# Reordering of the attention pair loop across PE, ACT, DVE and Pool, with the reciprocal refinement moved into the denominator's PSUM bank

A Trainium2 kernel in raw Bass, reviewed for correctness before it was run.

## The reference

~~~python
import numpy as np
import jax
import jax.numpy as jnp
def _softmax(x, axis=-1):
    return jax.nn.softmax(x, axis=axis)
def _gelu(x):
    return jax.nn.gelu(x, approximate=True)
def _silu(x):
    return jax.nn.silu(x)
def _sigmoid(x):
    return jax.nn.sigmoid(x)
def _layernorm(x, axis=-1, eps=1e-05):
    m = jnp.mean(x, axis=axis, keepdims=True)
    v = jnp.var(x, axis=axis, keepdims=True)
    return (x - m) / jnp.sqrt(v + eps)
def _scatter_add(tgt, idx, src, axis=0):
    return tgt.at[idx].add(src)
def _segment_sum(src, seg, n):
    return jax.ops.segment_sum(src, seg, n)
kernel_name = 'mk_prb_d1_jaxref_r8_8176f8'
def setup_inputs(seed: int=0):
    np.random.seed(seed)
    _w = jnp.asarray
    def _L0_attn_setup():
        import jax, jax.numpy as jnp
        import numpy as np
        B, S, D, H, DH = (4, 256, 128, 16, 64)
        SCALE = 1.0 / DH ** 0.5
        LN_EPS = 1e-05
        def _layer_norm(x, gamma, beta):
            mu = jnp.mean(x, axis=-1, keepdims=True)
            var = jnp.mean(jnp.square(x - mu), axis=-1, keepdims=True)
            return gamma * (x - mu) * jax.lax.rsqrt(var + LN_EPS) + beta
        key = jax.random.key(seed)
        ks = jax.random.split(key, 5)
        h = jax.random.normal(ks[0], (B, S, D), dtype=jnp.float32)
        Wq = SCALE * jax.random.normal(ks[1], (D, H * DH), dtype=jnp.float32)
        Wk = SCALE * jax.random.normal(ks[2], (D, H * DH), dtype=jnp.float32)
        Wv = SCALE * jax.random.normal(ks[3], (D, H * DH), dtype=jnp.float32)
        Wo = SCALE * jax.random.normal(ks[4], (H * DH, D), dtype=jnp.float32)
        gamma = jnp.ones((D,), dtype=jnp.float32)
        beta = jnp.zeros((D,), dtype=jnp.float32)
        return {'h': h, 'Wq': Wq, 'Wk': Wk, 'Wv': Wv, 'Wo': Wo, 'gamma': gamma, 'beta': beta}
    _L0_attn_in = _L0_attn_setup()
    def _L0_ffn_setup():
        import jax, jax.numpy as jnp
        import numpy as np
        D_MODEL, D_FF, N_EXPERTS, TOP_K = (128, 256, 8, 2)
        B, S = (2, 256)
        key = jax.random.key(seed)
        ks = jax.random.split(key, 6)
        sd = 1.0 / np.sqrt(D_MODEL)
        sf = 1.0 / np.sqrt(D_FF)
        return {'x': jax.random.normal(ks[0], (B, S, D_MODEL), jnp.float32), 'router_w': jax.random.normal(ks[1], (N_EXPERTS, D_MODEL), jnp.float32) * sd, 'gate_w': jax.random.normal(ks[2], (N_EXPERTS, D_MODEL, D_FF), jnp.float32) * sd, 'gate_b': jnp.zeros((N_EXPERTS, D_FF), jnp.float32), 'up_w': jax.random.normal(ks[3], (N_EXPERTS, D_MODEL, D_FF), jnp.float32) * sd, 'up_b': jnp.zeros((N_EXPERTS, D_FF), jnp.float32), 'down_w': jax.random.normal(ks[4], (N_EXPERTS, D_FF, D_MODEL), jnp.float32) * sf, 'down_b': jnp.zeros((N_EXPERTS, D_MODEL), jnp.float32)}
    _L0_ffn_in = _L0_ffn_setup()
    _d = {'L0_attn_h': _L0_attn_in['h'], 'L0_attn_Wq': _L0_attn_in['Wq'], 'L0_attn_Wk': _L0_attn_in['Wk'], 'L0_attn_Wv': _L0_attn_in['Wv'], 'L0_attn_Wo': _L0_attn_in['Wo'], 'L0_attn_gamma': _L0_attn_in['gamma'], 'L0_attn_beta': _L0_attn_in['beta'], 'L0_ffn_router_w': _L0_ffn_in['router_w'], 'L0_ffn_gate_w': _L0_ffn_in['gate_w'], 'L0_ffn_gate_b': _L0_ffn_in['gate_b'], 'L0_ffn_up_w': _L0_ffn_in['up_w'], 'L0_ffn_up_b': _L0_ffn_in['up_b'], 'L0_ffn_down_w': _L0_ffn_in['down_w'], 'L0_ffn_down_b': _L0_ffn_in['down_b']}
    _x0 = _d['L0_attn_h']
    _d['L0_attn_h'] = jax.random.normal(jax.random.fold_in(jax.random.key(seed), 1), (4, 512, 128), dtype=_x0.dtype)
    del _x0
    return _d
def reference(L0_attn_h, L0_attn_Wq, L0_attn_Wk, L0_attn_Wv, L0_attn_Wo, L0_attn_gamma, L0_attn_beta, L0_ffn_router_w, L0_ffn_gate_w, L0_ffn_gate_b, L0_ffn_up_w, L0_ffn_up_b, L0_ffn_down_w, L0_ffn_down_b):
    def _L0_attn_ref(h, Wq, Wk, Wv, Wo, gamma, beta):
        import jax, jax.numpy as jnp
        import numpy as np
        B, S, D, H, DH = (4, 256, 128, 16, 64)
        SCALE = 1.0 / DH ** 0.5
        LN_EPS = 1e-05
        def _layer_norm(x, gamma, beta):
            mu = jnp.mean(x, axis=-1, keepdims=True)
            var = jnp.mean(jnp.square(x - mu), axis=-1, keepdims=True)
            return gamma * (x - mu) * jax.lax.rsqrt(var + LN_EPS) + beta
        b, s, d = h.shape
        q = (h @ Wq).reshape(b, s, H, DH)
        k = (h @ Wk).reshape(b, s, H, DH)
        v = (h @ Wv).reshape(b, s, H, DH)
        scores = jnp.einsum('bind,bjnd->bijn', q, k) * SCALE
        probs = jax.nn.softmax(scores, axis=2)
        attn_vec = jnp.einsum('bijn,bjnd->bind', probs, v).reshape(b, s, H * DH)
        attn_out = attn_vec @ Wo
        return _layer_norm(h + attn_out, gamma, beta)
    def _L0_ffn_ref(x, router_w, gate_w, gate_b, up_w, up_b, down_w, down_b):
        import jax, jax.numpy as jnp
        import numpy as np
        D_MODEL, D_FF, N_EXPERTS, TOP_K = (128, 256, 8, 2)
        B, S = (2, 256)
        b, s, d = x.shape
        xf = x.reshape(b * s, d)
        n = xf.shape[0]
        router_logits = xf @ router_w.T
        probs = jax.nn.softmax(router_logits, axis=-1)
        topv, topi = jax.lax.top_k(probs, TOP_K)
        mask = jnp.zeros_like(probs).at[jnp.arange(n)[:, None], topi].set(1.0)
        probs = probs * mask
        probs = probs / (probs.sum(axis=-1, keepdims=True) + 1e-09)
        g = jnp.einsum('nd,edf->nef', xf, gate_w) + gate_b
        u = jnp.einsum('nd,edf->nef', xf, up_w) + up_b
        h = jax.nn.silu(g) * u
        expert_out = jnp.einsum('nef,efd->ned', h, down_w) + down_b
        y = jnp.einsum('ne,ned->nd', probs, expert_out)
        return y.reshape(b, s, d)
    x = L0_attn_h
    xn = _layernorm(x, axis=-1)
    x = x + _L0_attn_ref(xn, L0_attn_Wq, L0_attn_Wk, L0_attn_Wv, L0_attn_Wo, L0_attn_gamma, L0_attn_beta) + _L0_ffn_ref(xn, L0_ffn_router_w, L0_ffn_gate_w, L0_ffn_gate_b, L0_ffn_up_w, L0_ffn_up_b, L0_ffn_down_w, L0_ffn_down_b)
    return x
_drawn_inputs = setup_inputs
def setup_inputs(seed=0):
    import zlib
    import numpy as np
    out = dict(_drawn_inputs(seed))
    spreads = {'L0_attn_gamma': (1.0, 0.2),
     'L0_attn_beta': (0.0, 0.1),
     'L0_ffn_gate_b': (0.0, 0.339),
     'L0_ffn_up_b': (0.0, 0.336),
     'L0_ffn_down_b': (0.0, 0.1)}
    factors = {}
    for name, (base, spread) in spreads.items():
        noise = np.random.default_rng([zlib.crc32(name.encode()), seed]).standard_normal(out[name].shape)
        drawn = base * np.exp(spread * noise) if base else spread * noise
        out[name] = jnp.asarray(drawn.astype(out[name].dtype))
    for name, factor in factors.items():
        out[name] = (out[name] * factor).astype(out[name].dtype)
    return out
~~~

## The kernel before

This version passed the check below.

Parts that the change does not touch are left out, as marked.

~~~python
from contextlib import ExitStack
import concourse.bass as bass
from concourse import mybir
ALU = mybir.AluOpType
ACT = mybir.ActivationFunctionType
AX = mybir.AxisListType
F32 = mybir.dt.float32
F32R = mybir.dt.float32r
F16 = mybir.dt.float16
I32 = mybir.dt.int32
U32 = mybir.dt.uint32
P = 128
B, S, D = 4, 512, 128
T = B * S
NT = T // P
TB = S // P
DH = 64
NP = 8
E = 8
F = 256
NF = F // P
TILES = 39
GROUPS = 10
ROW = D + 2
HOST = 30
EPS = 1e-5
WARM = 12
FILL = 1
SCALE = DH ** -0.5
UP = 4096.0
def layer_kernel(nc: bass.Bass, x, wq, wk, wv, wo, gamma, beta, router_w,
# ... lines 32 to 34 left out
    with ExitStack() as ctx:
        def sb(name, shape, dt=F32):
            return ctx.enter_context(nc.sbuf_tensor(name, shape, dt))
        def sem(name):
            return ctx.enter_context(nc.semaphore(name))
# ... lines 40 to 97 left out
        hid = sums_16[:, 0, :, :].rearrange("p h s -> p (h s)").bitcast(F32).rearrange("p (a f) -> p a f", a=2)
        inv_den, guess = inverse[:, 0, :], inverse[:, 1, :]
        o_parts = (o_norm, guess)
        o_last = guess
        bias_part = inverse[0:16, :, :].rearrange("p a s -> p (a s)")[:, 0:2 * F + D].bitcast(F32R)
        rows = routed[0:E, 0, :, :].rearrange("p t e -> p (t e)")
# ... lines 104 to 126 left out
        xs = nc.dram_tensor("xs_sorted", (4 * GROUPS * P, ROW), F32).ap()
        ys = nc.dram_tensor("ys", (2 * T, D), F32).ap()
# ... lines 129 to 136 left out
        psum = ctx.enter_context(nc.psum_tensor("psum", [P, 8, 512], F32))
# ... lines 138 to 202 left out
        hi_ready = sem("hi_ready")
        lo_ready = sem("lo_ready")
        top_scores = sem("top_scores")
        top_ready = sem("top_ready")
        top_turned = sem("top_turned")
        shift_ready = sem("shift_ready")
        scores_ready = sem("scores_ready")
        probs_ready = sem("probs_ready")
        part_sums = sem("part_sums")
        sums_ready = sem("sums_ready")
        last_sums = sem("last_sums")
        pv_done = sem("pv_done")
        parts_made = sem("parts_made")
        sums_rounded = sem("sums_rounded")
        sums_split = sem("sums_split")
        den_ready = sem("den_ready")
        log_ready = sem("log_ready")
        guess_ready = sem("guess_ready")
        inv_ready = sem("inv_ready")
        o_ready = sem("o_ready")
        wo_ready = sem("wo_ready")
# ... lines 224 to 253 left out
        UNITS = NP * B
        LAST = UNITS - 1
        PAIRS = UNITS // 2
        END = PAIRS - 1
        FIRST = [(t, 0) for t in range(TB)] + [(0, 1)]
        FIRST_BANKS = (0, 1, 0, 1, turn_bank)
# ... lines 260 to 268 left out
        WHOLE = (0, 1, 2, 3)
        def splits(u):
            return sum(i not in WHOLE for i in range(u))
        def kq_bank(u):
            return {1: 2, 3: 0, 4: 4, 5: 0}.get(u, 4 * (u % 2))
# ... lines 274 to 280 left out
        def turned_at(u):
# ... lines 282 to 285 left out
            return turned[:, P * (u % 2):P * (u % 2) + P]
        def den_at(u):
            return 4 if u // 2 == END else den_bank
        def o_at(u):
            if u // 2 == END:
                return 5 + u % 2
            return 6 if u % 2 else 3
# ... lines 293 to 305 left out
        def _(pe):
# ... lines 307 to 353 left out
            def project(u):
# ... lines 355 to 360 left out
                for which, bank in ((1, kq_bank(u)), (0, kq_bank(u) + 1)):
                    if u == 1 and which == 0:
                        scores_for_max(0, 0)
                    o = psum[:, bank, :]
# ... lines 365 to 367 left out
            def scores_for_max(u, qt):
                kq = u % 4
                if qt == 0:
                    pe.wait_ge(hi_ready, 2 * u + 2)
                if qt >= 2 or u >= 4 and u % 2:
                    pe.wait_ge(top_ready, 4 * u + qt - 1)
                for h in range(2):
                    of = slice(DH * h, DH * h + DH)
                    mm = pe.matmul(psum[:, mx_bank(u, qt) + h, :], q_hi[of, kq, P * qt:P * qt + P], k_hi[of, kq, :],
                                   start=True, stop=True)
                mm.then_inc(top_scores, 1)
            def turn_max(u):
                pe.wait_ge(top_ready, 4 * u + 4)
                pe.matmul(turned_at(u), q_top[:, u % 2, :], ident_r[:, :], start=True, stop=True).then_inc(top_turned, 1)
            def turn_max_by_head(u):
                pe.wait_ge(top_ready, 4 * u + 4)
                for h in range(2):
                    of = slice(DH * h, DH * h + DH)
# ... lines 386 to 392 left out
                        pe.matmul(psum[:, sc_bank + 2 * (kt % 2) + h, :], of_k[of, kq, keys], of_q[of, kq, :],
                                  start=(n == 0), stop=False)
            def scores_shift(u, kt):
                for h in range(2):
                    of = slice(DH * h, DH * h + DH)
                    mm = pe.matmul(psum[:, sc_bank + 2 * (kt % 2) + h, :], ones_r[of, :], shift[of, u % 2, :],
                                   start=False, stop=True)
                mm.then_inc(scores_ready, 1)
            def values(u, kt):
                pair, par = u % NP, u % 2
                o = psum[:, o_at(u), :]
                for h in range(2):
                    at = P * pair + DH * h
                    mm = pe.matmul(o[DH * h:DH * h + DH, :], v_now[:, kt, at:at + DH],
                                   probs[:, par, kt, h, :], start=(kt == 0), stop=(kt == TB - 1))
                if kt == TB - 1:
                    mm.then_inc(pv_done, 1)
            def denominators(u):
                bank = den_at(u)
                if u >= 1:
                    pe.wait_ge(inv_ready, 2 * u - 1)
                if u in WHOLE:
                    pe.wait_ge(sums_ready, 2 * u + 2)
                    for h in range(2):
                        mm = pe.matmul(psum[DH * h:DH * h + DH, bank, :], ones[:, 0:DH], psums[:, u % 2, h, :],
                                       start=True, stop=True)
                else:
                    pe.wait_ge(sums_split, 2 * splits(u + 1))
                    for n in range(2):
                        for h in range(2):
                            mm = pe.matmul(psum[DH * h:DH * h + DH, bank, :], parts[:, :], sums_16[:, n, h, :],
                                           start=(n == 0), stop=(n == 1))
                mm.then_inc(den_ready, 1)
            def output_share(pair):
                if pair == 0:
                    pe.wait_ge(wo_loaded, 16)
                pe.wait_ge(added, pair)
                pe.wait_ge(o_ready, 2 * pair + 2)
                for t in range(TB):
                    for u in (2 * pair, 2 * pair + 1):
                        mm = pe.matmul(psum[:, share_bank, P * t:P * t + P], o_parts[u % 2][:, P * t:P * t + P],
                                       wo_sb[:, u % NP, :], start=(u % 2 == 0), stop=(u % 2 == 1))
                mm.then_inc(wo_ready, 1)
            def last_shares():
                pe.wait_ge(o_ready, LAST)
                for t in range(TB):
                    pe.matmul(psum[:, t, 0:D], o_norm[:, P * t:P * t + P], wo_sb[:, (LAST - 1) % NP, :],
                              start=True, stop=False)
                for t in range(TB):
                    if t % 2 == 0:
                        pe.wait_ge(o_ready, LAST + 1 + t // 2)
                    pe.matmul(psum[:, t, 0:D], o_last[:, P * t:P * t + P], wo_sb[:, LAST % NP, :],
                              start=False, stop=True).then_inc(wo_ready, 1)
            def first_pair():
                for kt in range(TB):
                    if kt == 0:
                        pe.wait_ge(lo_ready, 2)
                        pe.wait_ge(v_kept, TB)
                    if kt == 1:
                        pe.wait_ge(lo_ready, 4)
                    if kt >= 2:
                        pe.wait_ge(probs_ready, kt - 1)
# ... lines 455 to 465 left out
                turn_rows()
                turn_max(1)
                for kt in range(TB):
                    if kt == 0:
                        pe.wait_ge(lo_ready, 6)
                    if kt == 1:
                        pe.wait_ge(v_kept, len(FIRST) + 1)
# ... lines 473 to 481 left out
                project(3)
                pe.wait_ge(top_ready, 11)
                project(4)
                pe.wait_ge(probs_ready, 8)
                project_v(*slices(0)[1])
                project_v(*slices(0)[2])
                turn_max(2)
                route_logits(0, 7, 0)
                pe.wait_ge(lo_ready, 8)
                project(5)
                pe.wait_ge(v_kept, slices_before(1))
                denominators(0)
                values(0, 0)
                values(0, 1)
                pe.wait_ge(lo_ready, 10)
                scores_for_max(3, 0)
                pe.wait_ge(lo_ready, 12)
                scores_for_max(3, 1)
                values(0, 2)
                values(0, 3)
                scores_for_max(3, 2)
                scores_for_max(3, 3)
                pe.wait_ge(shift_ready, 3)
                for kt in range(TB):
                    values(1, kt)
                denominators(1)
                turn_max_by_head(3)
            def pair_scores(g):
                a = 2 * g
                for u in (a, a + 1):
                    for kt in range(TB):
                        if u == a and kt == 0:
                            pe.wait_ge(shift_ready, a + 2 if g > 1 else a + 1)
                            if g < END:
                                pe.wait_ge(lo_ready, 4 * g + 8)
                            if 2 <= g <= 4:
                                pe.wait_ge(xt_lo_ready, g - 1)
                            if g == 8:
                                pe.wait_ge(counts_kept, 2)
                            if g == 10:
                                pe.wait_ge(table_kept, 1)
                        if u == a and kt == 1:
                            pe.wait_ge(inv_ready, 4 * g - 1)
                        if u > a or kt >= 2:
                            pe.wait_ge(probs_ready, 4 * u + kt - 1)
                        scores(u, kt)
                        scores_shift(u, kt)
                        if g < END:
                            if u == a and kt == 0 and g == 1:
                                pe.wait_ge(logits_kept, 1)
                                pe.wait_ge(shift_ready, a + 2)
                            if u == a and kt == 1:
                                pe.wait_ge(o_ready, a)
                                if g >= 2:
                                    pe.wait_ge(added, g - 1)
                            scores_for_max(u + 2, kt)
            def pair_products(g):
                a, b = 2 * g, 2 * g + 1
                pe.wait_ge(probs_ready, 4 * b + 3)
                if g < END - 1:
                    project(a + 4)
                    pe.wait_ge(top_ready, 4 * b + 8 + 3)
                    project(b + 4)
                pe.wait_ge(probs_ready, 4 * b + 4)
                for t, half, bank in slices(g):
                    project_v(t, half, bank)
                if g < END:
                    if g < END - 1:
                        pe.wait_ge(lo_ready, 2 * a + 10)
                    turn_max(a + 2)
                    turn_max(b + 2)
                output_share(g - 1)
                if 2 <= g <= 4:
                    route_logits(g - 1, 6, 0)
                if g <= 3:
                    turn(g)
                if g == 7:
                    count_slots()
                if g == 9:
                    sum_table()
                if g == END - 1:
                    turn_group(0)
            def pair_values(g):
                a, b = 2 * g, 2 * g + 1
                pe.wait_ge(v_kept, slices_before(g + 1))
                if g == END:
                    pe.wait_ge(y_kept, TILES)
                denominators(a)
                for kt in range(TB):
                    values(a, kt)
                if 2 <= g <= 4:
                    pe.wait_ge(logits_kept, g)
                values(b, 0)
                denominators(b)
                for kt in range(1, TB):
                    values(b, kt)
            def count_slots():
                pe.wait_ge(slots_ready, 1)
                chosen = routed[:, 3, :, :].rearrange("p t e -> p (t e)")
                pe.matmul(psum[:, 1, 0:P], upper_ones[:, :], chosen, start=True, stop=True)
                pe.matmul(psum[:, 1, P:2 * P], ones[:, :], chosen, start=True, stop=True).then_inc(counted, 1)
            def sum_table():
                pe.wait_ge(table_ready, 1)
                pe.matmul(psum[0:1, 1, 0:4 * GROUPS], whose_r[:, :], sel_r[:, :], start=True, stop=True)\
                  .then_inc(table_summed, 1)
            def turn_group(g):
                pe.wait_ge(xs_loaded[g % 2], 16 * (g // 2) + 16)
                if g:
                    pe.wait_ge(xst_lo_ready, g)
                for k in range(4):
                    mm = pe.transpose(psum[:, in_bank, P * k:P * k + P], xs_in[:, g % 2, k, 0:D], ident[:, :])
                mm.then_inc(xs_turned, 1)
            def gate_up(i, e):
                g, o = i // 4, psum[:, gate_banks[i % 3], :]
                tok = slice(P * (i % 4), P * (i % 4) + P)
                if i % 4 == 0:
                    pe.wait_ge(xst_lo_ready, g + 1)
                if i == 0:
                    pe.wait_ge(biases_put, 32 * E)
                if i == 1:
                    pe.wait_ge(inv_ready, 2 * HOST - 1)
                if i == 2:
                    pe.wait_ge(added, END - 1)
                if i >= 3:
                    pe.wait_ge(hid_ready, i - 2)
                of_hi, of_lo = (w[:, bass.ds(e, 1), :].rearrange("p e f -> p (e f)") for w in (w_hi, w_lo))
                pe.matmul(o, xst_hi[:, g % 2, tok], of_hi, start=True, stop=False)
                pe.matmul(o, xst_hi[:, g % 2, tok], of_lo, start=False, stop=False)
                pe.matmul(o, xst_lo[:, g % 2, tok], of_hi, start=False, stop=True).then_inc(gate_ready, 1)
            def turn_hidden(i):
                pe.wait_ge(hid_ready, i + 1)
                if i == 0:
                    pe.wait_ge(o_ready, HOST - 1)
                if i >= 1:
                    pe.wait_ge(hid_kept, i)
                for c in range(NF):
                    mm = pe.transpose(psum[:, hid_bank, P * c:P * c + P], hid[:, i % 2, P * c:P * c + P], ident[:, :])
                mm.then_inc(hid_turned, 1)
            def down_bias(i):
                if i == 2:
                    pe.wait_ge(o_ready, HOST)
                if i >= 3:
                    pe.wait_ge(y_kept, i - 2)
# ... lines 625 to 634 left out
            def experts():
# ... lines 636 to 641 left out
                for i in range(TILES + 3):
# ... lines 643 to 645 left out
                    if i >= 3:
                        down_bias(i - 3)
                    if i % 4 == 1 and i // 4 + 1 < GROUPS:
                        turn_group(i // 4 + 1)
                    if 2 <= i <= TILES + 1:
# ... lines 651 to 666 left out
            for n, (t, half) in enumerate(FIRST):
                if n < 2:
                    pe.wait_ge(lo_ready, n + 1)
                elif n < TB:
                    pe.wait_ge(v_kept, n - 1)
                else:
                    turn_max(0)
                    pe.wait_ge(wv_split, 2)
                project_v(t, half, FIRST_BANKS[n])
# ... lines 676 to 678 left out
            for g in range(1, PAIRS):
                if g == END:
                    experts()
                    pe.wait_ge(hid_kept, TILES)
# ... lines 683 to 687 left out
        def _(act):
# ... lines 689 to 737 left out
            def upper(u):
                bank = kq_bank(u)
                act.wait_ge(qk_ready, 2 * u + 2)
                act.activation(kq_hi[:, u % 4, :, :], psum[:, bank:bank + 2, :], ACT.Copy).then_inc(hi_ready, 2)
            def round_sums(u, h):
                if u == len(WHOLE):
                    act.wait_ge(zeroed, 16 * GROUPS)
                if last(u):
                    act.wait_ge(last_sums, 3)
                else:
                    act.wait_ge(sums_ready, 2 * u + h + 1)
                act.wait_ge(den_ready, u)
                act.activation(sums_16[:, 0, h, :], psums[:, u % 2, h, :], ACT.Copy, scale=UP).then_inc(sums_rounded, 1)
            def guess_inverse(u):
                act.wait_ge(den_ready, u + 1)
                if u >= 1:
                    act.wait_ge(inv_ready, 2 * u)
                act.activation(guess[:, :], psum[:, den_at(u), :], ACT.Ln).then_inc(log_ready, 1)
                act.wait_ge(log_ready, u + 1)
                act.activation(guess[:, :], guess[:, :], ACT.Exp, scale=-1.0).then_inc(guess_ready, 1)
            def exponent(u, kt):
                act.wait_ge(scores_ready, 4 * u + kt + 1)
# ... lines 760 to 762 left out
            def exponents(u):
                if u >= 2:
                    act.wait_ge(sums_ready, 2 * u - 2)
                    act.wait_ge(pv_done, u - 1)
                for kt in range(TB):
                    if u == 1 and kt == TB - 1:
                        act.wait_ge(bias_split, 1)
                    exponent(u, kt)
# ... lines 771 to 776 left out
                upper(2)
                keep_slice(len(FIRST))
                keep_rows()
                exponents(1)
                inverse_root(1)
                upper(3)
                upper(4)
                keep_slice(len(FIRST) + 1)
                keep_slice(len(FIRST) + 2)
                upper(5)
                guess_inverse(0)
                norm(1)
                inverse_root(2)
                guess_inverse(1)
            def pair(g):
                a, b = 2 * g, 2 * g + 1
                exponents(a)
                exponents(b)
                if a not in WHOLE:
                    round_sums(a, 0)
                if g < END - 1:
                    upper(a + 4)
                if a not in WHOLE:
                    round_sums(a, 1)
                if g < END - 1:
                    upper(b + 4)
                for n in range(slices_before(g), slices_before(g + 1)):
                    keep_slice(n)
                if g == 5:
                    act.wait_ge(shifted, 1)
                    act.activation(routed[:, 2, :, :], routed[:, 0, :, :], ACT.Exp).then_inc(exp_ready, 1)
                if g == 7:
                    act.wait_ge(counted, 1)
                    act.activation(rank[:, :, :].rearrange("p t e -> p (t e)"), psum[:, 1, 0:P], ACT.Copy)\
                       .then_inc(counts_kept, 1)
                    act.activation(scan[:, 0, 8:, :].rearrange("p t e -> p (t e)"), psum[:, 1, P:2 * P], ACT.Copy)\
                       .then_inc(counts_kept, 1)
                if g == 9:
                    act.wait_ge(table_summed, 1)
                    act.activation(table[:, :], psum[0:1, 1, 0:4 * GROUPS], ACT.Copy).then_inc(table_kept, 1)
                if g <= 3:
                    copy_xt(g)
                if 2 <= g <= 5:
                    round_w(2 * g - 4)
                    round_w(2 * g - 3)
                guess_inverse(a)
                if b not in WHOLE:
                    round_sums(b, 0)
                    round_sums(b, 1)
                if g <= 2:
                    norm(g + 1)
                if g == 1:
                    inverse_root(3)
                if g == END - 1:
                    round_group(0)
                guess_inverse(b)
# ... lines 833 to 851 left out
            def experts():
                for i in range(TILES + 2):
                    if i < TILES:
                        silu(i)
                    if i >= 2:
                        keep_hidden(i - 2)
                    if i % 4 == 1 and i // 4 + 1 < GROUPS:
                        round_group(i // 4 + 1)
                act.preload_act_table_set("natural_log_exp_and_others")
# ... lines 861 to 875 left out
            for g in range(1, PAIRS):
                if g == END:
                    act.preload_act_table_set("silu_and_others")
                    experts()
# ... lines 880 to 882 left out
        def _(dve):
# ... lines 884 to 936 left out
            def lower_part(u, which):
                n = 1 - which
                hi, lo = kq_hi[:, u, n, :], kq_lo[:, u, n, :]
                dve.wait_ge(hi_ready, 2 * u + n + 1)
                dve.tensor_tensor(lo, psum[:, kq_bank(u) + n, :], hi.bitcast(F32), ALU.subtract).then_inc(lo_ready, 1)
            def lower(u):
                kq, bank = u % 4, kq_bank(u)
                dve.wait_ge(hi_ready, 2 * u + 2)
                dve.tensor_tensor(kq_lo[:, kq, :, :], psum[:, bank:bank + 2, :], kq_hi[:, kq, :, :].bitcast(F32),
                                  ALU.subtract).then_inc(lo_ready, 2)
            def maximum(u, qt):
                dve.wait_ge(top_scores, 4 * u + qt + 1)
                if qt == 0 and u >= 2:
                    dve.wait_ge(top_turned, u - 1)
                tops = q_top[:, u % 2, :].rearrange("p (h t) -> p h t", h=2)
                bank = mx_bank(u, qt)
                dve.tensor_reduce(tops[:, :, qt], psum[:, bank:bank + 2, :], AX.X, ALU.max).then_inc(top_ready, 1)
            def set_shift(u):
                dve.wait_ge(top_turned, u + 1)
                dve.tensor_tensor(shift[:, u % 2, :].rearrange("p (t q) -> p t q", t=TB),
                                  turned_at(u).unsqueeze(1).to_broadcast([P, TB, P]),
                                  pick[:, :].unsqueeze(2).to_broadcast([P, TB, P]), ALU.mult).then_inc(shift_ready, 1)
            def set_shifts(u):
                dve.wait_ge(top_turned, u + 2)
                both = turned.rearrange("p (a q) -> p a q", a=2).unsqueeze(2).to_broadcast([P, 2, TB, P])
                dve.tensor_tensor(shift[:, :, :].rearrange("p a (t q) -> p a t q", t=TB), both,
                                  pick[:, :].unsqueeze(1).unsqueeze(3).to_broadcast([P, 2, TB, P]), ALU.mult)\
                   .then_inc(shift_ready, 2)
            def invert(u):
                dve.wait_ge(guess_ready, u + 1)
                if u >= 1:
                    dve.wait_ge(o_ready, u)
                dve.tensor_tensor(inv_den[:, :], psum[:, den_at(u), :], guess[:, :], ALU.mult).then_inc(inv_ready, 1)
            def invert_more(u):
                dve.wait_ge(inv_ready, 2 * u + 1)
                dve.scalar_tensor_tensor(out=inv_den[:, :], in0=inv_den[:, :], scalar=2.0, in1=guess[:, :],
                                         op0=ALU.subtract, op1=ALU.mult).then_inc(inv_ready, 1)
            def lower_sums(u, h):
                dve.wait_ge(sums_rounded, 2 * splits(u) + h + 1)
                dve.scalar_tensor_tensor(out=sums_16[:, 1, h, :], in0=psums[:, u % 2, h, :], scalar=UP,
                                         in1=sums_16[:, 0, h, :], op0=ALU.mult, op1=ALU.subtract)\
                   .then_inc(sums_split, 1)
            def normalise(u):
                dve.wait_ge(pv_done, u + 1)
                dve.wait_ge(inv_ready, 2 * u + 2)
                if u >= 2:
                    dve.wait_ge(wo_ready, u // 2)
                dve.tensor_tensor(o_parts[u % 2][:, :], psum[:, o_at(u), :], inv_den[:, :], ALU.mult).then_inc(o_ready, 1)
            def sums_of_last():
                dve.wait_ge(probs_ready, 4 * LAST + 2)
                total, part = psums[:, LAST % 2, :, :], (probs[:, LAST % 2, kt, :, :] for kt in range(TB))
                dve.wait_ge(den_ready, LAST - 1)
                dve.tensor_tensor(total, next(part), next(part), ALU.add).then_inc(last_sums, 1)
                for n in range(2):
                    dve.wait_ge(probs_ready, 4 * LAST + 3 + n)
                    dve.wait_ge(last_sums, n + 1)
                    dve.tensor_tensor(total, total, next(part), ALU.add).then_inc(last_sums, 1)
            def first_pair():
                for qt in range(TB):
                    maximum(1, qt)
                lower(2)
                set_shift(1)
                keep_router_rest()
                variances(1)
                for qt in range(TB):
                    maximum(2, qt)
                lower(3)
                lower(4)
                set_shift(2)
                keep_logits(0, 7, 0)
# ... lines 1007 to 1012 left out
                normalise(0)
                maximum(3, 2)
                maximum(3, 3)
                set_shift(3)
                invert(1)
                invert_more(1)
            def pair(g):
                a, b = 2 * g, 2 * g + 1
                normalise(a - 1)
                if g == END:
                    experts()
                    sum_y(B - 1)
                    sums_of_last()
                    sum_y(B - 2)
                if g < END:
                    for u in (a + 2, b + 2):
                        for qt in range(TB):
                            maximum(u, qt)
                if a not in WHOLE:
                    lower_sums(a, 0)
                if g < END - 1:
                    lower(a + 4)
                if a not in WHOLE:
                    lower_sums(a, 1)
                if g < END - 1:
                    lower(b + 4)
                if g < END:
                    set_shifts(a + 2)
                add_share(g - 1)
                if 2 <= g <= 4:
                    keep_logits(g - 1, 6, 0)
                if g == 4:
                    dve.wait_ge(logits_kept, B)
                    dve.tensor_reduce(per_token[:, 0, :], prob[:, :, :], AX.X, ALU.max).then_inc(marked, 1)
                if g == 5:
                    mark(1, 3)
                if g == 6:
                    mark(3, 3)
                if g == 7:
                    dve.wait_ge(den_kept, 1)
                    dve.reciprocal(slot_cols[:, 0, :, 0], per_token[:, 2, :]).then_inc(weight_ready, 1)
                if g <= 3:
                    lower_xt(g)
                if b not in WHOLE:
                    lower_sums(b, 0)
                invert(a)
                if b not in WHOLE:
                    lower_sums(b, 1)
                invert_more(a)
                if g == 1:
                    variances(3)
                normalise(a)
                invert(b)
                invert_more(b)
                if g == END - 1:
                    lower_group(0)
                    keep_weights(0)
                for n, first in enumerate((7, 9, 12)):
                    if g == first:
                        base_variances(n, 0)
                        base_variances(n, 1)
                    if g == first + 1:
                        base_variances(n, 2)
                if g == 5:
                    mark(2, 1)
            def mark(n, row):
                dve.wait_ge(picked, n)
                dve.tensor_reduce(per_token[:, row, :], routed[:, 3, :, :], AX.X, ALU.max).then_inc(marked, 1)
            def add_share(pair):
                b = pair // TB
                dve.wait_ge(wo_ready, pair + 1)
                if pair >= 1:
# ... lines 1085 to 1139 left out
            def last_norm():
                dve.wait_ge(inv_ready, 2 * LAST + 2)
                dve.wait_ge(pv_done, LAST + 1)
                for half in range(2):
                    cols = slice(256 * half, 256 * half + 256)
                    dve.tensor_tensor(o_last[:, cols], psum[:, o_at(LAST), cols], inv_den[:, cols], ALU.mult)\
                       .then_inc(o_ready, 1)
            def last_rows():
# ... lines 1148 to 1205 left out
            def keep_y(i):
# ... lines 1207 to 1210 left out
                if i == 4:
                    dve.wait_ge(sums_ready, 2 * HOST)
                if i % 4 == 0:
                    dve.wait_ge(wcol_kept, i // 4 + 1)
                dve.tensor_scalar(y_out[n], psum[:, y_banks[i % 3], 0:D], wcol[:, i:i + 1], None, ALU.mult)\
                   .then_inc(y_kept, 1)
            def experts():
                base = 0
                for i in range(TILES + 3):
                    if i < TILES:
                        multiply(i)
                    if i == 3:
                        base_roots(0, 2)
                    if i % 4 == 2 and i // 4 + 1 < GROUPS:
                        lower_group(i // 4 + 1)
                    if i % 4 == 3 and i // 4 + 1 < GROUPS:
                        keep_weights(i // 4 + 1)
                    if i >= 3:
                        keep_y(i - 3)
                    if i >= 4 and i % 4 != 2 and base < 6 * TB:
                        if base < 3 * TB:
                            centre(base)
# ... lines 1233 to 1258 left out
        def _(pool):
            def first_sums(u):
                par = u % 2
                pool.wait_ge(probs_ready, 4 * u + 2)
                if u >= 2:
                    pool.wait_ge(den_ready, u - 1)
                pool.tensor_tensor(psums[:, par, :, :], probs[:, par, 0, :, :], probs[:, par, 1, :, :], ALU.add)\
                    .then_inc(part_sums, 1)
            def other_sums(u):
                par = u % 2
                pool.wait_ge(probs_ready, 4 * u + 4)
                if u >= 1:
                    pool.wait_ge(sums_ready, 2 * u)
                if u == HOST:
                    for n in range(4, len(y_out)):
                        pool.wait_ge(y_sent[n], 16 * len(range(n, TILES, len(y_out))))
# ... lines 1275 to 1277 left out
                for h in range(2):
                    pool.tensor_tensor(psums[:, par, h, :], psums[:, par, h, :], psums[:, 2, h, :], ALU.add)\
                        .then_inc(sums_ready, 1)
            def norm_scales(b):
                g = slice(TB * b, TB * b + TB)
# ... lines 1283 to 1389 left out
            def scatter(b, slot, t):
                if slot == 0 and t == 3 * TB:
                    pool.wait_ge(placed, 1)
                    pool.wait_ge(zeroed, 16 * GROUPS)
                if slot == 1 and t % TB == 0:
                    set_weights(b)
                    pool.wait_ge(weight_put, (3, 4, 2, 1)[b])
# ... lines 1397 to 1406 left out
            def extra(g):
# ... lines 1408 to 1433 left out
                if 8 <= g <= 13:
                    for b, slot, t in scatter_plan(g):
                        scatter(b, slot, t)
                if g == END - 1:
                    add_beta(0, 2)
            def add_beta(first, last):
# ... lines 1440 to 1490 left out
            pool.memset(whose[:, :], 0.0).then_inc(const_made, 1)
            pool.wait_ge(const_made, 18)
            pool.iota(whose[0:E, :], [[0, 1]], base=0, channel_multiplier=1, allow_small_or_imprecise_dtypes=True)\
                .then_inc(const_made, 1)
            pool.wait_ge(const_made, 19)
            pool.tensor_scalar(whose_r[:, :], whose[:, :], 0.0, None, ALU.add).then_inc(const_made, 1)
            def split_biases():
                pool.wait_ge(bias_rounded, 1)
                pool.tensor_tensor(bias_part[:, :].bitcast(F32), bias_part[:, :].bitcast(F32),
                                   is_lo[:, :].to_broadcast([16, 2 * F + D]), ALU.mult).then_inc(bias_rounded, 1)
                pool.wait_ge(bias_rounded, 2)
                pool.tensor_tensor(bias_r[0:16, :], bias_in[:, :], bias_part[:, :].bitcast(F32), ALU.add)\
                    .then_inc(bias_split, 1)
            split_biases()
            for g in range(PAIRS):
                if g == END:
                    pool.memset(eps_col, EPS).then_inc(eps_made, 1)
                    add_beta(2, B)
                    for i in range(TILES):
                        send_y(i)
                for u in (2 * g, 2 * g + 1):
                    if u < LAST:
                        first_sums(u)
                        other_sums(u)
                extra(g)
            for n, b in enumerate((1, 0)):
                part = rest[:, TB * b:TB * b + TB, :]
                pool.wait_ge(y_loaded[b], 32)
                pool.wait_ge(beta_added, B)
                pool.wait_ge(out_ready, TB * b + TB)
                if n:
                    pool.wait_ge(inv_ready, 2 * UNITS)
                for slot in range(2):
                    if slot:
                        pool.wait_ge(first_summed, 2 * n + 1)
                    pool.tensor_tensor(part, part, y_in[:, slot, TB * b:TB * b + TB, :], ALU.add).then_inc(first_summed, 1)
        @block.sync
        def _(sp):
            def load_expert(e):
                for n, w in enumerate((gate_w, up_w)):
                    cols = slice(F * n, F * n + F)
                    sp.dma_start(stage[:, e % 2, cols], w[e, :, :]).then_inc(w_loaded[e % 2], 16)
                    sp.dma_start(last_row[:, e % 2, cols], w[e, P - 1:P, :].to_broadcast([P, F])).then_inc(w_loaded[e % 2], 16)
            def load_group(g):
                if g >= 2:
                    sp.wait_ge(xs_turned, g - 1)
                    sp.wait_ge(wcol_kept, g - 1)
                sp.dma_start(xs_in[:, g % 2, :, :], xs[4 * P * g:4 * P * g + 4 * P, :].rearrange("(k p) f -> p k f", p=P))\
                  .then_inc(xs_loaded[g % 2], 16)
            def load_y(b):
                for slot in range(2):
# ... lines 1542 to 1613 left out
_INS = ['L0_attn_h', 'L0_attn_Wq', 'L0_attn_Wk', 'L0_attn_Wv', 'L0_attn_Wo', 'L0_attn_gamma', 'L0_attn_beta',
        'L0_ffn_router_w', 'L0_ffn_gate_w', 'L0_ffn_gate_b', 'L0_ffn_up_w', 'L0_ffn_up_b', 'L0_ffn_down_w',
        'L0_ffn_down_b']
_OUTS = [((4, 512, 128), 'float32')]
def kernel(**inputs):
# ... lines 1619 to 1624 left out
    for name in _INS:
        a = _np.ascontiguousarray(inputs[name])
        arrays[f"in_{name}_dram"] = a
        args.append(nc.dram_tensor(f"in_{name}_dram", a.shape, _mybir.dt.from_np(a.dtype), kind="ExternalInput").ap())
    for i, (shape, dtype) in enumerate(_OUTS):
        dt = _mybir.dt.from_np(_np.dtype(dtype))
        args.append(nc.dram_tensor(f"out_{i}_dram", shape, dt, kind="ExternalOutput").ap())
# ... lines 1632 to 1636 left out
~~~

## The change

The change keeps the intermediate of the reciprocal refinement in the denominator's PSUM bank, so that `inv_den` is written once per unit, and raises the `inv_ready` thresholds by one to match. It moves the transposes of the row maxima behind the output shares, routing and slot work in each pair, and groups the two halves of rounding and splitting the sums. Pool gains waits on `sums_split` and `last_sums`, so that its adds stay clear of the DVE instructions that read two SBUF operands.

~~~diff
--- before.py
+++ after.py
@@ -409,9 +409,9 @@
                     mm.then_inc(pv_done, 1)
             def denominators(u):
                 bank = den_at(u)
                 if u >= 1:
-                    pe.wait_ge(inv_ready, 2 * u - 1)
+                    pe.wait_ge(inv_ready, 2 * u)
                 if u in WHOLE:
                     pe.wait_ge(sums_ready, 2 * u + 2)
                     for h in range(2):
                         mm = pe.matmul(psum[DH * h:DH * h + DH, bank, :], ones[:, 0:DH], psums[:, u % 2, h, :],
@@ -520,9 +520,9 @@
                                 pe.wait_ge(counts_kept, 2)
                             if g == 10:
                                 pe.wait_ge(table_kept, 1)
                         if u == a and kt == 1:
-                            pe.wait_ge(inv_ready, 4 * g - 1)
+                            pe.wait_ge(inv_ready, 4 * g)
                         if u > a or kt >= 2:
                             pe.wait_ge(probs_ready, 4 * u + kt - 1)
                         scores(u, kt)
                         scores_shift(u, kt)
@@ -545,23 +545,26 @@
                 pe.wait_ge(probs_ready, 4 * b + 4)
                 for t, half, bank in slices(g):
                     project_v(t, half, bank)
                 if g < END:
-                    if g < END - 1:
-                        pe.wait_ge(lo_ready, 2 * a + 10)
-                    turn_max(a + 2)
-                    turn_max(b + 2)
+                    pe.wait_ge(top_ready, 4 * b + 8 + 4)
                 output_share(g - 1)
                 if 2 <= g <= 4:
                     route_logits(g - 1, 6, 0)
                 if g <= 3:
+                    pe.wait_ge(lo_ready, 2 * a + 10)
                     turn(g)
                 if g == 7:
                     count_slots()
                 if g == 9:
                     sum_table()
                 if g == END - 1:
                     turn_group(0)
+                if g < END:
+                    if g < END - 1:
+                        pe.wait_ge(lo_ready, 2 * a + 10)
+                    turn_max(a + 2)
+                    turn_max(b + 2)
             def pair_values(g):
                 a, b = 2 * g, 2 * g + 1
                 pe.wait_ge(v_kept, slices_before(g + 1))
                 if g == END:
@@ -571,11 +574,12 @@
                     values(a, kt)
                 if 2 <= g <= 4:
                     pe.wait_ge(logits_kept, g)
                 values(b, 0)
+                values(b, 1)
                 denominators(b)
-                for kt in range(1, TB):
-                    values(b, kt)
+                values(b, 2)
+                values(b, 3)
             def count_slots():
                 pe.wait_ge(slots_ready, 1)
                 chosen = routed[:, 3, :, :].rearrange("p t e -> p (t e)")
                 pe.matmul(psum[:, 1, 0:P], upper_ones[:, :], chosen, start=True, stop=True)
@@ -598,9 +602,9 @@
                     pe.wait_ge(xst_lo_ready, g + 1)
                 if i == 0:
                     pe.wait_ge(biases_put, 32 * E)
                 if i == 1:
-                    pe.wait_ge(inv_ready, 2 * HOST - 1)
+                    pe.wait_ge(inv_ready, 2 * HOST)
                 if i == 2:
                     pe.wait_ge(added, END - 1)
                 if i >= 3:
                     pe.wait_ge(hid_ready, i - 2)
@@ -793,13 +797,11 @@
                 exponents(a)
                 exponents(b)
                 if a not in WHOLE:
                     round_sums(a, 0)
+                    round_sums(a, 1)
                 if g < END - 1:
                     upper(a + 4)
-                if a not in WHOLE:
-                    round_sums(a, 1)
-                if g < END - 1:
                     upper(b + 4)
                 for n in range(slices_before(g), slices_before(g + 1)):
                     keep_slice(n)
                 if g == 5:
@@ -965,12 +967,13 @@
             def invert(u):
                 dve.wait_ge(guess_ready, u + 1)
                 if u >= 1:
                     dve.wait_ge(o_ready, u)
-                dve.tensor_tensor(inv_den[:, :], psum[:, den_at(u), :], guess[:, :], ALU.mult).then_inc(inv_ready, 1)
+                den = psum[:, den_at(u), :]
+                dve.tensor_tensor(den, den, guess[:, :], ALU.mult).then_inc(inv_ready, 1)
             def invert_more(u):
                 dve.wait_ge(inv_ready, 2 * u + 1)
-                dve.scalar_tensor_tensor(out=inv_den[:, :], in0=inv_den[:, :], scalar=2.0, in1=guess[:, :],
+                dve.scalar_tensor_tensor(out=inv_den[:, :], in0=psum[:, den_at(u), :], scalar=2.0, in1=guess[:, :],
                                          op0=ALU.subtract, op1=ALU.mult).then_inc(inv_ready, 1)
             def lower_sums(u, h):
                 dve.wait_ge(sums_rounded, 2 * splits(u) + h + 1)
                 dve.scalar_tensor_tensor(out=sums_16[:, 1, h, :], in0=psums[:, u % 2, h, :], scalar=UP,
@@ -982,8 +985,9 @@
                 if u >= 2:
                     dve.wait_ge(wo_ready, u // 2)
                 dve.tensor_tensor(o_parts[u % 2][:, :], psum[:, o_at(u), :], inv_den[:, :], ALU.mult).then_inc(o_ready, 1)
             def sums_of_last():
+                dve.wait_ge(sums_ready, 2 * LAST)
                 dve.wait_ge(probs_ready, 4 * LAST + 2)
                 total, part = psums[:, LAST % 2, :, :], (probs[:, LAST % 2, kt, :, :] for kt in range(TB))
                 dve.wait_ge(den_ready, LAST - 1)
                 dve.tensor_tensor(total, next(part), next(part), ALU.add).then_inc(last_sums, 1)
@@ -1029,16 +1033,12 @@
                         for qt in range(TB):
                             maximum(u, qt)
                 if a not in WHOLE:
                     lower_sums(a, 0)
+                    lower_sums(a, 1)
                 if g < END - 1:
                     lower(a + 4)
-                if a not in WHOLE:
-                    lower_sums(a, 1)
-                if g < END - 1:
                     lower(b + 4)
-                if g < END:
-                    set_shifts(a + 2)
                 add_share(g - 1)
                 if 2 <= g <= 4:
                     keep_logits(g - 1, 6, 0)
                 if g == 4:
@@ -1052,16 +1052,17 @@
                     dve.wait_ge(den_kept, 1)
                     dve.reciprocal(slot_cols[:, 0, :, 0], per_token[:, 2, :]).then_inc(weight_ready, 1)
                 if g <= 3:
                     lower_xt(g)
-                if b not in WHOLE:
-                    lower_sums(b, 0)
+                if g < END:
+                    set_shifts(a + 2)
                 invert(a)
-                if b not in WHOLE:
-                    lower_sums(b, 1)
                 invert_more(a)
                 if g == 1:
                     variances(3)
+                if b not in WHOLE:
+                    lower_sums(b, 0)
+                    lower_sums(b, 1)
                 normalise(a)
                 invert(b)
                 invert_more(b)
                 if g == END - 1:
@@ -1507,18 +1508,25 @@
                     pool.memset(eps_col, EPS).then_inc(eps_made, 1)
                     add_beta(2, B)
                     for i in range(TILES):
                         send_y(i)
-                for u in (2 * g, 2 * g + 1):
-                    if u < LAST:
-                        first_sums(u)
-                        other_sums(u)
+                a, b = 2 * g, 2 * g + 1
+                first_sums(a)
+                other_sums(a)
+                if a not in WHOLE:
+                    pool.wait_ge(sums_split, 2 * splits(a + 1))
+                if b < LAST:
+                    first_sums(b)
+                    other_sums(b)
+                if b not in WHOLE and 2 <= g <= 8:
+                    pool.wait_ge(sums_split, 2 * splits(b + 1))
                 extra(g)
             for n, b in enumerate((1, 0)):
                 part = rest[:, TB * b:TB * b + TB, :]
                 pool.wait_ge(y_loaded[b], 32)
                 pool.wait_ge(beta_added, B)
                 pool.wait_ge(out_ready, TB * b + TB)
+                pool.wait_ge(last_sums, 3)
                 if n:
                     pool.wait_ge(inv_ready, 2 * UNITS)
                 for slot in range(2):
                     if slot:
~~~

## The check

The check is the build for the chip, then a run in the instruction-level simulator with its race detector on. The run must end, and the outputs must be finite and agree with the reference within bounds. The ways it can end:

A. it passes
B. a data race: two accesses to the same memory (SBUF, PSUM or DRAM) that nothing orders, a PSUM bank conflict among them
C. a semaphore race: a wait that different increments can meet, or an increment or clear that is not ordered with a wait and can change what the wait sees
D. deadlock or hang: instructions wait on each other for ever, whether the build finds the cycle, the simulator stops, or the run times out
E. NaN or inf turns up in an output or on the way
F. wrong values: finite, but they differ from the reference by more than the check allows
G. a read of memory that was never written or still holds another tile's data, or an access out of bounds
H. the build refuses the kernel: no space, an operand or instruction that the hardware rules do not allow, or a check of the builder such as low-precision accumulation
I. the chip stops the program with an error

## The review, before the run

**Denominator bank.** `invert` now writes `den` in place, and `invert_more` reads it behind `inv_ready >= 2u+1`. Each unit adds two to `inv_ready`, so the bank is free at 2(u+1).
- `denominators(u)` waits for 2u, `pair_scores` for 4g, and `gate_up` at i = 1 for 2*HOST. All three are exact.
- ACT overwrites `guess` for unit u only after `inv_ready >= 2u`.
- Each of the two DVE instructions has one PSUM tensor input, and the algebra `(den*guess - 2)*guess` is unchanged. Safe.

**Sums.** The increments of `sums_rounded` and `sums_split` keep the order a0, a1, b0, b1. `round_sums(b)` still waits for `den_ready >= b` before it reuses `sums_16`. `lower_sums(b)` now follows `invert_more(a)`, which is also what `denominators(b)` waits for. No cycle there.

**Pool waits.** The wait after `other_sums(a)` needs `lower_sums(a)`. That needs the pair's maxima and ACT's `round_sums(a)` after `exponents(b)`. `exponents(b)` needs sums only through a-1, so it does not need Pool's next step.

The wait before `extra(g)` needs `denominators(a)` of the same pair. It would close a cycle if `extra(7)` produced `slots_ready` or `extra(6)` produced `picked` 3. The places where these are consumed suggest one pair earlier, but those bodies are not shown.

At g = 15, `sums_of_last` waits for 62, which Pool reaches before its own wait. The tail wait on `last_sums` depends on nothing later in Pool.

**Moved `turn_max`.** `output_share` and `route_logits` need the banks of the maxima free. The new `pe.wait_ge(top_ready, 4 * b + 8 + 4)` covers them. DVE's `set_shifts` moved behind `add_share`, `keep_logits` and `lower_xt`, so for these the orders agree.

**Banks 0 and 1: least trusted.** In `pair_products(g)`, `project(a + 4)` has an even unit. `kq_bank` therefore gives 0, and the product fills banks 0 and 1. ACT `upper(a+4)` and then DVE `lower(a+4)` read `psum[:, 0:2, :]`. The bank is free at `lo_ready >= 2a+10`.

Formerly that wait stood ahead of everything that followed in the function. Now it stands before `turn(g)` only for g <= 3, and again before `turn_max` at the very end. `count_slots()` at g = 7 and `sum_table()` at g = 9 both write bank 1 and now run before it.

For g = 7, a = 14 and b = 15, and unit 18 sits in banks 0 and 1. The PE waits shown between `project(18)` and `count_slots` are:
- `top_ready` 71 and 72. DVE does those maxima before `lower_sums(14)` and `lower(18)`.
- `probs_ready` 64, from ACT's exponents, before `upper(18)`.
- `added` 6, from `add_share(5)` in DVE's pair 6.
- `o_ready` 14, from `normalise(13)` at the start of DVE's pair 7.
- `slots_ready` 1, from Pool, which follows `mark(3, 3)` in DVE's pair 6.

None of these follows `lower(18)`, which needs `lo_ready` 38. The unshown waits inside `project` and `project_v` are unlikely to, since callers place the bank waits.

The timing also goes the wrong way. After `top_ready` 72 DVE still has two `lower_sums` to do, and these wait for ACT. PE has only the eight small matmuls of `output_share`. `count_slots` would therefore write columns 0 to 255 of bank 1 while ACT and DVE still have to read unit 18's q there.

This is an unordered PE write against reads of the same bytes. The Trainium skill's PSUM page says that PE against another engine in one bank and quadrant collides and is not arbitrated. `sum_table` repeats it with unit 22. Without a detector the result would be a wrong q for that unit.

`turn_group(0)` at g = 14 had no `lo_ready` wait before, and no projection runs then. Safe.

Chances: A 8%, B 75%, C 1%, D 11%, E 1%, F 3%, G 0.5%, H 0.3%, I 0.2%.

Forecast: B

## The result

The version failed with a data race.

~~~text
PsumBankConflict: PSUM bank conflict (core 0): PE WRITE(psum) and the earlier Activation READ(psum) both use PSUM bank 1, partitions 0-31, and nothing orders them: the earlier instruction is Activation instruction #193 and engine PE is only synchronized with Activation instructions through #190. Two engines may not access one 2048-byte PSUM bank within the same 32-partition quadrant at the same time, reads included and whether or not their bytes overlap (here partitions 0-127 on Activation and 0-127 on PE): the bank is one single-ported RAM per partition and the hardware does not arbitrate. On trn2 the NEFF runs to completion and NRT reports TRAINIUM_NC_ERROR_TYPE_PSUM_COLLISION (NRT_EXEC_COMPLETED_WITH_ERR, code 1004), a colliding read can return corrupted data and a colliding Activation or DVE write is mostly dropped; measured for every pairing of a PE write, an Activation read or write and a DVE read or write in one block, clean across quadrants and across banks. Order the two with a semaphore wait, or put them on different banks. (neuron-cc's scheduler fences such pairs, in a pass concourse does not run; Tile serializes the accesses to each PSUM bank.)
Prior Instruction I-4824 : ACT Activation out=[dt.float32r@kq_hi_set+2048:[[4096, 128], [1, 1024]]] in=[dt.float32@psum_set:[[4096, 128], [1, 1024]], 0, 1, 0] func=ActivationFunctionType.Copy  update:S[hi_ready]+=2
Current Instruction I-1524 :  PE Matmult wait:S[slots_ready]>=1 out=[dt.float32@psum_set+512:[[4096, 128], [1, 128]]] in=[dt.float32@routed_set+384:[[512, 128], [1, 128]], dt.float32@upper_ones_set:[[128, 128], [1, 128]]] start_tensor_calc=True stop_tensor_calc=True tile_size=(128, 128) tile_position=(0, 0) 
~~~

## The repair

A later version passed the same check. Against the failing version:

~~~diff
--- before.py
+++ after.py
@@ -542,32 +542,31 @@
                     project(a + 4)
                     pe.wait_ge(top_ready, 4 * b + 8 + 3)
                     project(b + 4)
                 pe.wait_ge(probs_ready, 4 * b + 4)
                 for t, half, bank in slices(g):
                     project_v(t, half, bank)
                 if g < END:
                     pe.wait_ge(top_ready, 4 * b + 8 + 4)
                 output_share(g - 1)
+                if g < END - 1:
+                    pe.wait_ge(lo_ready, 2 * a + 10)
                 if 2 <= g <= 4:
                     route_logits(g - 1, 6, 0)
                 if g <= 3:
-                    pe.wait_ge(lo_ready, 2 * a + 10)
                     turn(g)
                 if g == 7:
                     count_slots()
                 if g == 9:
                     sum_table()
                 if g == END - 1:
                     turn_group(0)
                 if g < END:
-                    if g < END - 1:
-                        pe.wait_ge(lo_ready, 2 * a + 10)
                     turn_max(a + 2)
                     turn_max(b + 2)
             def pair_values(g):
                 a, b = 2 * g, 2 * g + 1
                 pe.wait_ge(v_kept, slices_before(g + 1))
                 if g == END:
                     pe.wait_ge(y_kept, TILES)
                 denominators(a)
                 for kt in range(TB):
~~~

## Which parts matter

Each of these was run through the same check:

- only the part of the repair at lines 551 to 551 (from `if 2 <= g <= 4:`) of the failing version: passed the check
- only the part of the repair at lines 554 to 554 (from `pe.wait_ge(lo_ready, 2 * a + 10)`) of the failing version: failed with a data race, as before
- only the part of the repair at lines 563 to 564 (from `if g < END - 1:`) of the failing version: failed with a data race, as before

## Why

**The fault.** The change moved the wait on `lo_ready` past matmuls that it used to protect. Before the change, `pair_products(g)` ran `pe.wait_ge(lo_ready, 2 * a + 10)` ahead of `output_share`, `count_slots()` and `sum_table()` for every g below `END - 1`. After it, the wait stands before `turn(g)` only for g <= 3, and otherwise at the end of the function, before `turn_max`. `count_slots()` at g = 7 therefore runs before it.

**The instructions in the message.** The current instruction is a matmul that waits on `slots_ready` and writes 128 columns at `psum_set+512`. With 512 fp32 per bank, that is the start of bank 1: the first matmul of `count_slots`, which runs in trip g = 7.

The prior instruction is an ACT Copy of 1024 elements from offset 0 of PSUM, so it reads banks 0 and 1, and it adds 2 to `hi_ready`. That is `upper(u)` with `kq_bank(u)` equal to 0. Its output is at `kq_hi_set+2048`, which is slot 2 of four slots of 1024, so u % 4 = 2. In trip 7, a = 14, and `project(a + 4)` and `upper(a+4)` handle unit 18. `kq_bank(18)` is 0 and 18 % 4 is 2, so both fields agree.

**The missing order.** In code order, ACT's `pair(7)` does the exponents of units 14 and 15, two `round_sums(14, ...)`, then `upper(18)`. PE's latest visible wait on ACT before `count_slots` is `pe.wait_ge(probs_ready, 4 * b + 4)`, which is 64 and covers only the exponents. If each call is one ACT instruction, the last exponent is #190, the two `round_sums` are #191 and #192, and `upper(18)` is #193. That matches the numbers in the message, although the body of `exponent` is partly left out.

The other PE waits do not help.
- `top_ready` 72 is reached by DVE's maxima, which come before `lower(18)` in DVE's order.
- `added` 6 and `o_ready` 14 are reached earlier still.
- `slots_ready` gave no later ordering with ACT, as the tool's "only synchronized with Activation instructions through #190" shows.

**What cures it.** The repair inserts `if g < END - 1:` with `pe.wait_ge(lo_ready, 2 * a + 10)` directly after `output_share(g - 1)`. At g = 7 the value is 38. Each unit adds two to `lo_ready`, so 38 is reached only when `lower(18)` has finished reading banks 0 and 1. `lower(18)` itself waits for `hi_ready` 38, which `upper(18)` supplies. The one wait therefore orders `count_slots` behind both readers. It is a real ordering, not a way of silencing the check. Applied alone, this part passed.

The two deletions, at line 554 and at lines 563 to 564, remove waits on the same semaphore and value that the inserted line has already met. Each applied alone still failed with a data race. They have nothing to do with the cure.

**Not settled.** `sum_table()` at g = 9 writes bank 1 in the same way, with unit 22 in banks 0 and 1. By the visible code it is exposed too, though the producer of `table_ready` is not shown, and the tool's message names one conflict. DVE's read in `lower(18)` is likewise unordered by the visible code, and was not reported. Guarding only trips 7 and 9 was not run. The inserted wait also precedes `route_logits`, and no run shows that it is needed there.

## On a chip

Yes, it can do harm: the Trainium skill's PSUM page states that a TensorE write meeting a ScalarE read in one bank and quadrant is not arbitrated, raises `PSUM_COLLISION` with status 1004, and can return wrong data to the reader. By the code, a `count_slots` that wins the race outright would also overwrite projected values of unit 18 before they are copied. Whether the two meet on a given run depends on timing, which nothing shown measures.

## The review in hindsight

The forecast was right, and it named the place, the unit and the bank that the tool's message then pointed to. The deciding step was to list every PE wait shown between `project(18)` and `count_slots` and to test each against the reads of unit 18 by ACT and DVE: "None of these follows `lower(18)`, which needs `lo_ready` 38." The tool's synchronization limit confirms the same gap on ACT's side.

One sentence goes further than its evidence. "`count_slots` would therefore write columns 0 to 255 of bank 1 while ACT and DVE still have to read" is a claim about timing that no code line proves. The message establishes only that nothing orders the two. In the message ACT's read even counts as the earlier instruction. The missing order was enough for the verdict. The extension to `sum_table` and unit 22 follows from the visible code but was not shown by a run.

## What to carry to other kernels

When a semaphore wait is moved down a function together with the operation it sits beside, list every later statement it used to precede and check which of them touch the bank it was guarding. A guard may protect rarely taken branches, such as one that runs in a single trip, so work out banks and semaphore values for that trip. For a wait on another semaphore, check for each reader whether its increment comes after the completion of that reader's last read of the bank, either on the reader's own engine or through a chain of waits on it. Count every engine that reads the bank, since an unordered read beside a PE write to the same PSUM bank and 32-partition quadrant is already a conflict, even where the bytes do not overlap.
